# A change to a kernel

A Trainium2 kernel in raw Bass. Each change is traced through the code before it is run; then its result is given, and at the end why.

## The inputs

The reference program's inputs, by name, type and shape:

~~~text
L0_attn_x: float32 [4, 512, 128]
L0_attn_Wq: float32 [128, 128]
L0_attn_bq: float32 [128]
L0_attn_Wk: float32 [128, 128]
L0_attn_bk: float32 [128]
L0_attn_Wv: float32 [128, 128]
L0_attn_bv: float32 [128]
L0_ffn_W_enc: float32 [128, 256]
L0_ffn_b_enc: float32 [256]
L0_ffn_W_s2c: float32 [256, 64]
L0_ffn_b_s2c: float32 [64]
L0_ffn_Wr: float32 [64, 8]
L0_ffn_br: float32 [8]
L0_ffn_W1: float32 [8, 64, 128]
L0_ffn_b1: float32 [8, 128]
L0_ffn_W2: float32 [8, 128, 64]
L0_ffn_b2: float32 [8, 64]
L0_ffn_W_c2s: float32 [64, 256]
L0_ffn_b_c2s: float32 [256]
L0_ffn_W_dec: float32 [256, 128]
L0_ffn_b_dec: float32 [128]
L0_ffn_ln_g: float32 [128]
L0_ffn_ln_b: float32 [128]
~~~

## The kernel

This version passes the check below. Parts that the changes do not touch are left out, as marked.

~~~python
from contextlib import ExitStack
import concourse.bass as bass
from concourse import mybir
ALU = mybir.AluOpType
ACT = mybir.ActivationFunctionType
AX_X = mybir.AxisListType.X
F32 = mybir.dt.float32
F32R = mybir.dt.float32r
BF16 = mybir.dt.bfloat16
U32 = mybir.dt.uint32
P = 128
EPS = 1e-5
# ... lines 13 to 18 left out
):
    B, S, D = x.shape
    H = W_enc.shape[1]
    M = W_s2c.shape[1]
# ... lines 23 to 28 stand in the diff
    R_Q, R_K, R_ENC, R_C2S, R_B1 = 0, 1, 2, 2 + HC, 2 + 2 * HC
    R_S2C = R_B1 + E
    ROWS = R_S2C + 1
    x_dram = x.rearrange("b (p t) d -> b p t d", t=T)
    out_dram = out.rearrange("b (p t) d -> b p t d", t=T)
    with ExitStack() as ctx:
        def sb(name, shape, dt=F32):
            return ctx.enter_context(nc.sbuf_tensor(name, shape, dt))
        def psum(name):
            return ctx.enter_context(nc.psum_tensor(name, [P, 512], F32))
        def sem(name):
            return ctx.enter_context(nc.semaphore(name))
        ident = sb("ident", [P, P])
# ... lines 42 to 48 stand in the diff
        bv_all = sb("bv_all", [P, D])
        bias_rows = sb("bias_rows", [ROWS, P])
        bias_cols = sb("bias_cols", [P, ROWS])
        bias_half = sb("bias_half", [P, 2 * HC])
        bq_scaled = sb("bq_scaled", [P, 1])
        w_enc = sb("w_enc", [P, H])
        w_s2c_raw = sb("w_s2c_raw", [P, HC, M])
        w_s2c = sb("w_s2c", [P, HC, 2, M])
# ... lines 57 to 69 left out
        w_c2s_hi = sb("w_c2s_hi", [P, H], F32R)
        w_c2s_lo = sb("w_c2s_lo", [P, H], F32R)
        w_dec_raw = sb("w_dec_raw", [P, HC, D])
        w_dec = sb("w_dec", [P, HC, D])
# ... lines 74 to 81 left out
        x_in = sb("x_in", [P, B, T, D])
        x_mid = sb("x_mid", [P, B, T, D])
        x_out = sb("x_out", [P, B, T, D])
        xn = sb("xn", [P, 2, T, D])
# ... lines 86 to 90 left out
        prob_sum = sb("prob_sum", [P, 2, T])
        probs = sb("probs", [P, 2, T, S])
        probsT = sb("probsT", [P, 2, T, T, P])
        attn = sb("attn", [P, 2, T, D])
        hn = sb("hn", [P, 2, T, D])
        hT = sb("hT", [P, 2, S])
        spikes = sb("spikes", [P, 2, HC, S])
# ... lines 98 to 113 left out
        moe_parts = sb("moe_parts", [P, 2, S], F32R)
        spikes2 = sb("spikes2", [P, 2, HC, S])
        z1 = sb("z1", [P, 2, T, D])
        z = sb("z", [P, 2, T, D])
        zn = sb("zn", [P, 2, T, D])
        LN_X, LN_ATT, LN_MID, LN_DEC, LN_Z = range(5)
        stats = sb("stats", [P, 5, 2, T, 6])
        mean_var = sb("mean_var", [P, 5, 2, T, 2])
# ... lines 122 to 142 stand in the diff
        d_qkv = sem("d_qkv")
        d_rows = sem("d_rows")
# ... lines 145 to 153 left out
        d_out = sem("d_out")
        g_zero = sem("g_zero")
        g_const = sem("g_const")
# ... lines 157 to 169 stand in the diff
        pe_bcont = sem("pe_bcont")
        pe_bdec = sem("pe_bdec")
# ... lines 172 to 177 left out
        pe_o = sem("pe_o")
# ... lines 179 to 188 left out
        a_q = sem("a_q")
        a_k = sem("a_k")
        a_exp = sem("a_exp")
        a_pT = sem("a_pT")
        a_hT = sem("a_hT")
        a_enc = sem("a_enc")
        a_cont = sem("a_cont")
        a_e2 = sem("a_e2")
        a_h = sem("a_h")
        a_c2s = sem("a_c2s")
# ... lines 199 to 204 left out
        v_bdec = sem("v_bdec")
        v_stats = [sem(f"v_stats{n}") for n in range(5)]
        v_mv = [sem(f"v_mv{n}") for n in range(5)]
        v_xn = sem("v_xn")
# ... lines 209 to 214 stand in the diff
        v_logit = sem("v_logit")
        v_top = sem("v_top")
# ... lines 217 to 219 left out
        v_gated = sem("v_gated")
# ... lines 221 to 224 left out
        v_z1 = sem("v_z1")
        v_z = sem("v_z")
        v_zn = sem("v_zn")
        v_out = sem("v_out")
        block = ctx.enter_context(nc.Block())
        @block.sync
        def _(sp):
            def row(vec, n=1):
                return vec.rearrange("(a d) -> a d", a=n)
            sp.dma_start(x_in[:, 0], x_dram[0]).then_inc(d_x[0], 16)
            sp.dma_start(wq[:, :], Wq).then_inc(d_qkv, 16)
            sp.dma_start(bias_rows[R_Q:R_Q + 1, :], row(bq)).then_inc(d_rows, 16)
            sp.dma_start(bias_rows[R_K:R_K + 1, :], row(bk)).then_inc(d_rows, 16)
            sp.dma_start(wk[:, :], Wk).then_inc(d_qkv, 16)
            sp.dma_start(bias_rows[R_ENC:R_ENC + HC, :], row(b_enc, HC)).then_inc(d_rows, 16)
            sp.dma_start(bias_rows[R_C2S:R_C2S + HC, :], row(b_c2s, HC)).then_inc(d_rows, 16)
            sp.dma_start(bias_rows[R_B1:R_B1 + E, :], b1).then_inc(d_rows, 16)
            for half in range(2):
                sp.dma_start(bias_rows[R_S2C:R_S2C + 1, half * M:(half + 1) * M], row(b_s2c)).then_inc(d_rows, 16)
            sp.dma_start(wv[:, :], Wv).then_inc(d_qkv, 16)
            sp.dma_start(bv_all[:, :], bv.partition_broadcast(P)).then_inc(d_qkv, 16)
            sp.dma_start(x_in[:, 1], x_dram[1]).then_inc(d_x[1], 16)
            sp.dma_start(w_s2c_raw[:, :, :], W_s2c.rearrange("(c p) m -> p c m", p=P)).then_inc(d_s2c, 16)
            for half in range(2):
                sp.dma_start(w1_raw[half * M:(half + 1) * M], W1.rearrange("e m h -> m e h")).then_inc(d_w1, 16)
            sp.dma_start(w_enc[:, :], W_enc).then_inc(d_enc, 16)
            sp.dma_start(w_r[:, :], Wr).then_inc(d_router, 16)
            sp.dma_start(br_all[:, :], br.partition_broadcast(P)).then_inc(d_router, 16)
            sp.dma_start(b2_all[:, :], b2.rearrange("e m -> (e m)").partition_broadcast(P)).then_inc(d_b2, 16)
            sp.dma_start(w2[:, :, :], W2.rearrange("e h m -> h e m")).then_inc(d_w2, 16)
            sp.dma_start(w_dec_raw[:, :, :], W_dec.rearrange("(c p) d -> p c d", p=P)).then_inc(d_dec, 16)
            sp.dma_start(b_dec_row[:, :], row(b_dec)).then_inc(d_dec, 16)
            for half in range(2):
                sp.dma_start(w_c2s_raw[half * M:(half + 1) * M], W_c2s).then_inc(d_c2s, 16)
            sp.dma_start(x_in[:, 2], x_dram[2]).then_inc(d_x[2], 16)
            sp.dma_start(g_all[:, :], ln_g.partition_broadcast(P)).then_inc(d_ln, 16)
# ... lines 261 to 269 stand in the diff
            nc.gpsimd.memset(warm[:, :], 0.0).then_inc(g_warm, 1)
            nc.gpsimd.memset(minus_half[:, :], -0.5).then_inc(g_const, 1)
# ... lines 272 to 298 stand in the diff
            nc.gpsimd.memset(b_dec_stack[:, :], 0.0).then_inc(g_zero_rows, 1)
            nc.gpsimd.memset(b2_stack[:, :], 0.0).then_inc(g_zero_rows, 1)
            for e in range(E):
# ... lines 302 to 320 stand in the diff
                act.wait_ge(pe_xnT, b + 1)
                nc.scalar.activation(xnT[:, b % 2], ps_a[:, :], ACT.Identity).then_inc(a_xnT, 1)
            def q_out(b):
                act.wait_ge(pe_q, b + 1)
                nc.scalar.activation(qT[:, b % 2], ps_a[:, :], ACT.Identity, bias=bq_scaled[:, :],
                                     scale=SCALE).then_inc(a_q, 1)
            def k_out(b):
                act.wait_ge(pe_k, b + 1)
                nc.scalar.activation(kT[:, b % 2], ps_a[:, :], ACT.Identity,
                                     bias=bias_cols[:, R_K:R_K + 1]).then_inc(a_k, 1)
            def exps(b, t):
                act.wait_ge(v_max, T * b + t + 1)
                nc.scalar.activation(probs[:, b % 2, t], ps_s[t % 2][:, :], ACT.Exp, bias=neg_max[:, b % 2, t:t + 1],
                                     accum_out=prob_sum[:, b % 2, t:t + 1]).then_inc(a_exp, 1)
            def pT_out(b, t):
                act.wait_ge(pe_pT, T * b + t + 1)
                nc.scalar.activation(probsT[:, b % 2, t], ps_t[:, :].rearrange("p (k q) -> p k q", k=T),
                                     ACT.Identity).then_inc(a_pT, 1)
            def hT_out(b):
                act.wait_ge(pe_hT, b + 1)
# ... lines 341 to 347 stand in the diff
                if b == 0:
                    act.wait_ge(v_bcont, 1)
                nc.scalar.activation(cont[:, b % 2], slot(F_CONT)[:, :], ACT.Identity,
                                     bias=b_cont[:, :]).then_inc(a_cont, 1)
# ... lines 352 to 354 left out
            def relu(b, e):
                act.wait_ge(pe_h, E * b + e + 1)
                if e == 0 and b >= 1:
                    act.wait_ge(pe_y, T * b)
                nc.scalar.activation(hidden[:, e], slot(F_H + e)[:, :], ACT.Relu,
# ... lines 360 to 379 stand in the diff
            act.wait_ge(v_bias2, 3)
            q_out(0)
            xnT_out(1)
            exps(0, 0)
            pT_out(0, 0)
            q_out(1)
            exps(0, 1)
            pT_out(0, 1)
            exps(0, 2)
            k_out(1)
            pT_out(0, 2)
# ... lines 391 to 413 stand in the diff
                    pT_out(n, 1)
                relu(b, 3)
# ... lines 416 to 442 stand in the diff
                pe.wait_ge(v_xn, T * (b + 1))
                if b == 0:
                    pe.wait_ge(g_const, 2)
# ... lines 446 to 452 stand in the diff
            def project_q(b):
# ... lines 454 to 456 left out
                nc.tensor.matmul(ps_a[:, :], wq[:, :], xnT[:, b % 2], start=True, stop=True).then_inc(pe_q, 1)
            def project_k(b):
                if b >= 1:
                    pe.wait_ge(a_q, b + 1)
                nc.tensor.matmul((ps_a if b else ps_s[1])[:, :], wk[:, :], xnT[:, b % 2],
                                 start=True, stop=True).then_inc(pe_k, 1)
            def project_v(b):
                if b >= 1:
                    pe.wait_ge(a_k, b)
                for t in range(T):
                    mm = nc.tensor.matmul((ps_a if b else ps_t)[:, t * P:(t + 1) * P],
                                          xnT[:, b % 2, t * P:(t + 1) * P], wv[:, :], start=True, stop=True)
                mm.then_inc(pe_v, 1)
            def scores(b, t):
                if t == 0 and b == 0:
                    pe.wait_ge(a_q, 1)
                    pe.wait_ge(v_k0, 1)
                elif t == 0:
                    pe.wait_ge(a_k, b)
                if T * b + t >= 2:
                    pe.wait_ge(a_exp, T * b + t - 1)
                nc.tensor.matmul(ps_s[t % 2][:, :], qT[:, b % 2, t * P:(t + 1) * P], kT[:, b % 2],
                                 start=True, stop=True).then_inc(pe_s, 1)
            def turn_probs(b, t):
                pe.wait_ge(a_exp, T * b + t + 1)
                if T * b + t >= 1:
                    pe.wait_ge(a_pT, T * b + t)
                else:
                    pe.wait_ge(v_v, 1)
                for k in range(T):
                    mm = nc.tensor.transpose(ps_t[:, k * P:(k + 1) * P], probs[:, b % 2, t, k * P:(k + 1) * P],
                                             ident[:, :])
                mm.then_inc(pe_pT, 1)
            def attend(b, t):
# ... lines 491 to 507 stand in the diff
            def encode(b, c):
                pe.wait_ge(a_hT, b + 1)
# ... lines 510 to 524 stand in the diff
                mm.then_inc(pe_cont, 1)
            def route(b):
# ... lines 527 to 532 stand in the diff
                mm.then_inc(pe_logit, 1)
            def hidden_units(b, e):
                if e == 0:
# ... lines 536 to 543 stand in the diff
                    pe.wait_ge(a_h, E * b + e - 2)
                nc.tensor.matmul(slot(F_H + e)[:, :], w1_hi[:, e], cont_parts[:, b % 2], start=True, stop=False)
                nc.tensor.matmul(slot(F_H + e)[:, :], w1_lo[:, e], cont_parts[:, b % 2], start=False,
                                 stop=True).then_inc(pe_h, 1)
            def expert_out(b, t):
# ... lines 549 to 552 left out
                if t == T - 1:
                    pe.wait_ge(v_gated, T * b + 1)
                if t < T - 1:
                    pe.wait_ge(a_h, E * b + E - 2 + t)
                y = slot(F_Y + t)
                nc.tensor.matmul(y[:, :], ones_bf[:, :], b2_stack[:, :], start=True, stop=False)
                for e in range(E):
                    if t == 0:
                        pe.wait_ge(a_h, E * b + e + 1)
                    mm = nc.tensor.matmul(y[:, e * M:(e + 1) * M], hidden[:, e, t * P:(t + 1) * P], w2[:, e],
                                          start=False, stop=(e == E - 1))
                mm.then_inc(pe_y, 1)
            def turn_moe(b):
                pe.wait_ge(v_moe2, T * (b + 1))
                for t in range(T):
                    mm = nc.tensor.transpose(slot(F_MT)[:, t * P:(t + 1) * P],
                                             moe[:, b % 2, t].rearrange("p a m -> p (a m)"), ident[:, :])
# ... lines 570 to 580 stand in the diff
                if b == 0:
                    pe.wait_ge(v_bdec, 8)
                for t in range(T):
                    d = slot(F_DEC)[:, t * P:(t + 1) * P]
                    nc.tensor.matmul(d, ones_bf[:, :], b_dec_stack[:, :], start=True, stop=False)
                    for c in range(HC):
                        mm = nc.tensor.matmul(d, spikes2[:, b % 2, c, t * P:(t + 1) * P], w_dec[:, c],
                                              start=False, stop=(c == HC - 1))
                mm.then_inc(pe_dec, 1)
            turn_x(0)
            pe.wait_ge(d_rows, 16 * 7)
            nc.tensor.transpose(ps_o[:, 0:ROWS], bias_rows[:, :], ident[0:ROWS, 0:ROWS]).then_inc(pe_bias, 1)
            project_q(0)
            project_k(0)
            project_v(0)
            turn_x(1)
            scores(0, 0)
            scores(0, 1)
            project_q(1)
            turn_probs(0, 0)
            pe.wait_ge(g_s2c, 2)
            pe.wait_ge(g_const, 4)
            pe.wait_ge(v_bias, 1)
            for c in range(HC):
                mm = nc.tensor.matmul(ps_o[:, 0:1], w_s2c[:, c], ones[:, 0:1], start=(c == 0), stop=(c == HC - 1))
            mm.then_inc(pe_bcont, 1)
            scores(0, 2)
            pe.wait_ge(v_bcont, 1)
            attend(0, 0)
            turn_probs(0, 1)
            scores(0, 3)
            project_k(1)
            attend(0, 1)
            turn_probs(0, 2)
            project_v(1)
            attend(0, 2)
# ... lines 617 to 649 stand in the diff
                    scores(n, 3)
# ... lines 651 to 664 stand in the diff
                expert_out(b, 1)
                if more2:
                    turn_x(m)
                expert_out(b, 2)
                if more2:
                    project_q(m)
# ... lines 671 to 710 stand in the diff
                                        bv_all[:, :].unsqueeze(1).to_broadcast([P, T, D]), ALU.add).then_inc(v_v, 1)
            def row_max(b, t):
# ... lines 713 to 730 stand in the diff
                dve.wait_ge(v_hi, b + 1)
                nc.vector.tensor_tensor(cont_parts[M:P, b % 2], cont[M:P, b % 2],
                                        cont_parts[M:P, b % 2].bitcast(F32), ALU.subtract).then_inc(v_cont, 1)
            def router_top(b):
                i = b % 2
                dve.wait_ge(pe_logit, b + 1)
                nc.vector.tensor_tensor(logits[:, i], slot(F_LOGIT)[:, 0:T * E].rearrange("p (t e) -> p t e", t=T),
                                        br_all[:, :].unsqueeze(1).to_broadcast([P, T, E]), ALU.add).then_inc(v_logit, 1)
                dve.wait_ge(v_logit, b + 1)
                for t in range(T):
                    nc.vector.max(top[:, i, t], logits[:, i, t]).then_inc(v_top, 1)
                for t in range(T):
                    dve.wait_ge(v_top, T * b + t + 1)
                    nc.vector.max_index(top_no[:, i, t], top[:, i, t], logits[:, i, t]).then_inc(v_topno, 1)
                nc.vector.tensor_tensor(top_diff[:, i], top[:, i, :, 1], top[:, i, :, 0], ALU.subtract).then_inc(v_diff, 1)
            def router_gates(b):
# ... lines 747 to 765 left out
                nc.vector.tensor_tensor(gate[:, i], pick1[:, i], pick2[:, i], ALU.add).then_inc(v_gate, 2)
# ... lines 767 to 769 left out
            def combine(b, t):
# ... lines 771 to 775 left out
                nc.vector.tensor_tensor(gated[:, n % 2], slot(F_Y + t)[:, :].rearrange("p (e m) -> p e m", e=E),
                                        gate[:, b % 2, t].unsqueeze(2).to_broadcast([P, E, M]),
                                        ALU.mult).then_inc(v_gated, 1)
                if t >= 1:
                    double(b, t - 1)
                dve.wait_ge(v_gated, n + 1)
                nc.vector.tensor_reduce(moe[:, b % 2, t, 0], gated[:, n % 2].rearrange("p e m -> p m e"), AX_X,
                                        ALU.add).then_inc(v_moe, 1)
                if t == T - 1:
                    double(b, t)
            def split_moe(b):
                dve.wait_ge(pe_moeT, b + 1)
                nc.vector.tensor_copy(moe_parts[:, b % 2], slot(F_MT)[:, :]).then_inc(v_mhi, 1)
                dve.wait_ge(v_mhi, b + 1)
                nc.vector.tensor_tensor(moe_parts[M:P, b % 2], slot(F_MT)[M:P, :],
# ... lines 791 to 818 stand in the diff
            nc.vector.tensor_copy(bias_cols[:, :], ps_o[:, 0:ROWS]).then_inc(v_bias, 1)
            dve.wait_ge(v_bias, 1)
            nc.vector.tensor_scalar(bq_scaled[:, :], bias_cols[:, R_Q:R_Q + 1], SCALE, None, ALU.mult).then_inc(v_bias2, 1)
            nc.vector.tensor_scalar(bias_half[:, 0:HC], bias_cols[:, R_ENC:R_ENC + HC], 0.5, None,
                                    ALU.mult).then_inc(v_bias2, 1)
            nc.vector.tensor_scalar(bias_half[:, HC:2 * HC], bias_cols[:, R_C2S:R_C2S + HC], 0.5, None,
                                    ALU.mult).then_inc(v_bias2, 1)
# ... lines 826 to 828 left out
            nc.vector.tensor_scalar(kT[:, 0], ps_s[1][:, :], bias_cols[:, R_K:R_K + 1], None, ALU.add).then_inc(v_k0, 1)
            add_bv(0)
            row_max(0, 0)
            row_max(0, 1)
            dve.wait_ge(pe_bcont, 1)
            nc.vector.tensor_tensor(b_cont[:, :], ps_o[:, 0:1], bias_cols[:, R_S2C:R_S2C + 1], ALU.add).then_inc(
                v_bcont, 1)
            row_max(0, 2)
            dve.wait_ge(d_w1, 32)
            nc.vector.tensor_copy(w1_hi[:, :, :], w1_raw[:, :, :]).then_inc(v_w1, 1)
            row_max(0, 3)
            dve.wait_ge(v_w1, 1)
# ... lines 841 to 848 stand in the diff
                nc.vector.tensor_tensor(rest, row, hi, ALU.subtract).then_inc(s, 1)
                dve.wait_ge(s, base + 2)
                nc.vector.tensor_copy(mid, rest).then_inc(s, 1)
                dve.wait_ge(s, base + 3)
# ... lines 853 to 860 stand in the diff
            dve.wait_ge(g_zero_rows, 2)
# ... lines 862 to 867 stand in the diff
                if b == 1:
# ... lines 869 to 884 stand in the diff
                    nc.vector.tensor_copy(w_c2s_hi[:, :], w_c2s_raw[:, :]).then_inc(v_c2s, 1)
# ... lines 886 to 916 stand in the diff
        "L0_ffn_ln_g", "L0_ffn_ln_b"]
# ... lines 918 to 933 left out
~~~

## The check

Each version is built for the chip and then run in the instruction-level simulator with its race detector on. The run must end, and the outputs must be finite and agree with the reference within bounds. A version can fail by a data race, a semaphore race, a deadlock, NaN or inf, wrong values, a read of memory that it has not written, or a refusal by the build. The simulator fills memory that was never written with NaN and refuses most reads of bytes that still belong to an earlier tile.

## Change 1, to the kernel above

~~~diff
--- before.py
+++ after.py
@@ -23,6 +23,7 @@
     E = Wr.shape[1]
     EH = W1.shape[2]
     T = S // P
+    TH = T // 2
     HC = H // P
     assert D == P and EH == P and M == 64 and E == 8 and T * D == 512 and E * M == 512
     SCALE = float(D) ** -0.5
@@ -42,7 +43,7 @@
         ones = sb("ones", [P, P])
         ones_bf = sb("ones_bf", [P, P], BF16)
         expert_no = sb("expert_no", [P, E])
-        minus_half = sb("minus_half", [P, T])
+        minus_half = sb("minus_half", [P, TH])
         wq = sb("wq", [P, D])
         wk = sb("wk", [P, D])
         wv = sb("wv", [P, D])
@@ -122,21 +123,15 @@
         eps_term = sb("eps_term", [P, 2, T])
         var_eps = sb("var_eps", [P, 5, 2, T])
         rstd = sb("rstd", [P, 5, 2, T])
-        neg_mean = sb("neg_mean", [P, 5, 2, T])
-        shift = sb("shift", [P, 5, 2, T])
         warm = sb("warm", [P, 1])
         ps_s = [psum("ps_s0"), psum("ps_s1")]
         ps_t = psum("ps_t")
         ps_a = psum("ps_a")
         ps_o = psum("ps_o")
         ring = [psum("ps_f0"), psum("ps_f1"), psum("ps_f2")]
-        F_ENC, F_CONT, F_LOGIT, F_H = 0, HC, 1 + HC, 2 + HC
+        F_HT, F_ENC, F_MT, F_C2S, F_CONT, F_DEC, F_LOGIT, F_H = 0, (1, 3), 2, (4, 5), 6, 7, 8, 9
         F_Y = F_H + E
-        F_MT = F_Y + T
-        F_HT = F_MT + 1
-        F_C2S = F_HT + 1
-        F_DEC = F_C2S + HC
-        assert (F_DEC + 1) % 3 == 0
+        assert (F_Y + T) % 3 == 0
         def slot(product):
             return ring[product % 3]
         d_x = [sem(f"d_x{b}") for b in range(B)]
@@ -157,13 +152,9 @@
         g_s2c = sem("g_s2c")
         g_dec = sem("g_dec")
         g_zero_rows = sem("g_zero_rows")
-        g_eps = [sem(f"g_eps{n}") for n in range(5)]
-        g_shift = [sem(f"g_shift{n}") for n in range(5)]
         g_warm = sem("g_warm")
-        v_negm = [sem(f"v_negm{n}") for n in range(5)]
+        v_veps = [sem(f"v_veps{n}") for n in range(5)]
         v_k0 = sem("v_k0")
-        a_attn = sem("a_attn")
-        a_hn = sem("a_hn")
         a_warm = sem("a_warm")
         g_rstd = [sem(f"g_rstd{n}") for n in range(5)]
         pe_bias = sem("pe_bias")
@@ -209,6 +200,8 @@
         v_v = sem("v_v")
         v_max = sem("v_max")
         v_epst = sem("v_epst")
+        v_attn = sem("v_attn")
+        v_hn = sem("v_hn")
         v_mid = sem("v_mid")
         v_hi = sem("v_hi")
         v_cont = sem("v_cont")
@@ -261,9 +254,11 @@
             sp.dma_start(b_all[:, :], ln_b.partition_broadcast(P)).then_inc(d_ln, 16)
             sp.dma_start(x_in[:, 3], x_dram[3]).then_inc(d_x[3], 16)
             for b in range(B):
-                sp.wait_ge(v_out, b + 1)
-                sp.dma_start(out_dram[b], x_out[:, b]).then_inc(d_out, 16)
-            sp.wait_ge(d_out, 16 * B)
+                for h in range(2):
+                    part = slice(TH * h, TH * (h + 1))
+                    sp.wait_ge(v_out, 2 * b + h + 1)
+                    sp.dma_start(out_dram[b, :, part], x_out[:, b, part]).then_inc(d_out, 16)
+            sp.wait_ge(d_out, 16 * 2 * B)
         @block.gpsimd
         def _(pool):
             nc.gpsimd.memset(ident[:, :], 0.0).then_inc(g_zero, 1)
@@ -272,27 +267,17 @@
             pool.wait_ge(g_zero, 1)
             nc.gpsimd.affine_select(out=ident[:, :], in_=ident[:, :], compare_op=ALU.not_equal, fill=1.0, base=0,
                                     pattern=[[-1, P]], channel_multiplier=1).then_inc(g_const, 1)
-            def inverse_std(n, b):
-                i = b % 2
-                pool.wait_ge(v_mv[n], T * (b + 1))
-                variance = mean_var[:, n, i, :, 1]
-                if n == LN_ATT:
-                    pool.wait_ge(v_epst, b + 1)
-                    nc.gpsimd.tensor_tensor(var_eps[:, n, i], variance, eps_term[:, i], ALU.add).then_inc(g_eps[n], 1)
-                else:
-                    nc.gpsimd.tensor_scalar(var_eps[:, n, i], variance, EPS, None, ALU.add).then_inc(g_eps[n], 1)
-                pool.wait_ge(g_eps[n], b + 1)
-                nc.gpsimd.tensor_tensor(rstd[:, n, i], var_eps[:, n, i], minus_half[:, :], ALU.pow).then_inc(
-                    g_rstd[n], 1)
-                if n in (LN_ATT, LN_MID):
-                    pool.wait_ge(g_rstd[n], b + 1)
-                    pool.wait_ge(v_negm[n], b + 1)
-                    nc.gpsimd.tensor_tensor(shift[:, n, i], neg_mean[:, n, i], rstd[:, n, i], ALU.mult).then_inc(
-                        g_shift[n], 1)
-            inverse_std(LN_X, 0)
+            def inverse_std(n, b, h):
+                part = (slice(None), n, b % 2, slice(TH * h, TH * (h + 1)))
+                pool.wait_ge(v_veps[n], 2 * b + h + 1)
+                nc.gpsimd.tensor_tensor(rstd[part], var_eps[part], minus_half[:, :], ALU.pow).then_inc(g_rstd[n], 1)
+            pool.wait_ge(g_const, 2)
+            for h in range(2):
+                inverse_std(LN_X, 0, h)
             nc.gpsimd.memset(ones[:, :], 1.0).then_inc(g_const, 1)
             nc.gpsimd.memset(ones_bf[:, :], 1.0).then_inc(g_const, 1)
-            inverse_std(LN_X, 1)
+            for h in range(2):
+                inverse_std(LN_X, 1, h)
             pool.wait_ge(d_s2c, 16)
             for half in range(2):
                 nc.gpsimd.tensor_scalar(w_s2c[:, :, half], w_s2c_raw[:, :, :], 0.5, None, ALU.mult).then_inc(g_s2c, 1)
@@ -302,19 +287,18 @@
                 nc.gpsimd.memset(expert_no[:, e:e + 1], float(e)).then_inc(g_const, 1)
             pool.wait_ge(d_dec, 32)
             nc.gpsimd.tensor_scalar(w_dec[:, :, :], w_dec_raw[:, :, :], 0.5, None, ALU.mult).then_inc(g_dec, 1)
-            inverse_std(LN_ATT, 0)
-            inverse_std(LN_MID, 0)
-            for b in range(B):
-                if b >= 1:
-                    inverse_std(LN_DEC, b - 1)
-                    inverse_std(LN_Z, b - 1)
-                if b + 2 < B:
-                    inverse_std(LN_X, b + 2)
-                if b + 1 < B:
-                    inverse_std(LN_ATT, b + 1)
-                    inverse_std(LN_MID, b + 1)
-            inverse_std(LN_DEC, B - 1)
-            inverse_std(LN_Z, B - 1)
+            for b in range(B + 1):
+                for h in range(2 if b >= 1 else 0):
+                    inverse_std(LN_DEC, b - 1, h)
+                for h in range(2 if b >= 1 else 0):
+                    inverse_std(LN_Z, b - 1, h)
+                for h in range(2 if 2 <= b + 1 < B else 0):
+                    inverse_std(LN_X, b + 1, h)
+                if b < B:
+                    inverse_std(LN_ATT, b, 0)
+                    inverse_std(LN_MID, b, 0)
+                    inverse_std(LN_ATT, b, 1)
+                    inverse_std(LN_MID, b, 1)
         @block.scalar
         def _(act):
             def xnT_out(b):
@@ -341,7 +325,7 @@
                 nc.scalar.activation(hT[:, b % 2], slot(F_HT)[:, :], ACT.Identity).then_inc(a_hT, 1)
             def encode(b, c):
                 act.wait_ge(pe_enc, HC * b + c + 1)
-                nc.scalar.activation(spikes[:, b % 2, c], slot(F_ENC + c)[:, :], ACT.Tanh,
+                nc.scalar.activation(spikes[:, b % 2, c], slot(F_ENC[c])[:, :], ACT.Tanh,
                                      bias=bias_half[:, c:c + 1], scale=0.5).then_inc(a_enc, 1)
             def cont_out(b):
                 act.wait_ge(pe_cont, b + 1)
@@ -360,20 +344,8 @@
                                      bias=bias_cols[:, R_B1 + e:R_B1 + e + 1]).then_inc(a_h, 1)
             def spike(b, c):
                 act.wait_ge(pe_c2s, HC * b + c + 1)
-                nc.scalar.activation(spikes2[:, b % 2, c], slot(F_C2S + c)[:, :], ACT.Tanh,
+                nc.scalar.activation(spikes2[:, b % 2, c], slot(F_C2S[c])[:, :], ACT.Tanh,
                                      bias=bias_half[:, HC + c:HC + c + 1], scale=0.5).then_inc(a_c2s, 1)
-            def attn_norm(b):
-                act.wait_ge(g_shift[LN_ATT], b + 1)
-                for t in range(T):
-                    nc.scalar.activation(attn[:, b % 2, t], ps_o[:, t * P:(t + 1) * P], ACT.Identity,
-                                         bias=shift[:, LN_ATT, b % 2, t:t + 1],
-                                         scale=rstd[:, LN_ATT, b % 2, t:t + 1]).then_inc(a_attn, 1)
-            def mid_norm(b):
-                act.wait_ge(g_shift[LN_MID], b + 1)
-                for t in range(T):
-                    nc.scalar.activation(hn[:, b % 2, t], x_mid[:, b, t], ACT.Identity,
-                                         bias=shift[:, LN_MID, b % 2, t:t + 1],
-                                         scale=rstd[:, LN_MID, b % 2, t:t + 1]).then_inc(a_hn, 1)
             act.wait_ge(g_warm, 1)
             nc.scalar.activation(warm[:, :], warm[:, :], ACT.Exp).then_inc(a_warm, 1)
             xnT_out(0)
@@ -391,23 +363,20 @@
             exps(0, 3)
             pT_out(0, 3)
             exps(1, 0)
-            attn_norm(0)
-            mid_norm(0)
+            exps(1, 1)
             hT_out(0)
+            for c in range(HC):
+                encode(0, c)
+            cont_out(0)
             for b in range(B):
                 n, m = b + 1, b + 2
                 more, more2 = n < B, m < B
-                encode(b, 0)
-                encode(b, 1)
-                if more:
-                    exps(n, 1)
-                cont_out(b)
+                relu(b, 0)
                 if more:
                     pT_out(n, 0)
-                relu(b, 0)
+                relu(b, 1)
                 if more:
                     exps(n, 2)
-                relu(b, 1)
                 relu(b, 2)
                 second_exp(b)
                 if more:
@@ -416,27 +385,29 @@
                 if more:
                     exps(n, 3)
                 relu(b, 4)
+                if more:
+                    pT_out(n, 2)
                 relu(b, 5)
-                if more:
-                    pT_out(n, 2)
                 relu(b, 6)
+                if more:
+                    pT_out(n, 3)
                 relu(b, 7)
-                if more:
-                    pT_out(n, 3)
                 if more2:
                     xnT_out(m)
-                if more:
-                    attn_norm(n)
-                if more2:
                     q_out(m)
                     k_out(m)
                 if more:
-                    mid_norm(n)
                     hT_out(n)
+                    for c in range(HC):
+                        encode(n, c)
+                if more2:
+                    exps(m, 0)
                 for c in range(HC):
                     spike(b, c)
-                if more2:
-                    exps(m, 0)
+                if more:
+                    cont_out(n)
+                if more2:
+                    exps(m, 1)
         @block.tensor
         def _(pe):
             def turn_x(b):
@@ -446,7 +417,7 @@
                 elif b == 1:
                     pe.wait_ge(a_q, 1)
                 else:
-                    pe.wait_ge(v_v, b)
+                    pe.wait_ge(v_attn, T * (b - 1) + TH)
                 for t in range(T):
                     mm = nc.tensor.transpose(ps_a[:, t * P:(t + 1) * P], xn[:, b % 2, t], ident[:, :])
                 mm.then_inc(pe_xnT, 1)
@@ -491,17 +462,19 @@
                 pe.wait_ge(a_pT, T * b + t + 1)
                 if t == 0:
                     pe.wait_ge(v_v, b + 1)
-                    if b >= 1:
-                        pe.wait_ge(a_attn, T * b)
+                if t == 0 and b == 0:
+                    pe.wait_ge(a_q, 2)
+                if t == TH and b >= 1:
+                    pe.wait_ge(v_attn, T * b)
                 for k in range(T):
-                    mm = nc.tensor.matmul(ps_o[:, t * P:(t + 1) * P], probsT[:, b % 2, t, k], v[:, b % 2, k],
+                    mm = nc.tensor.matmul((ps_o if t >= TH or b == 0 else ps_a)[:, t * P:(t + 1) * P], probsT[:, b % 2, t, k], v[:, b % 2, k],
                                           start=(k == 0), stop=(k == T - 1))
-                if t == T - 1:
+                if t % TH == TH - 1:
                     mm.then_inc(pe_o, 1)
             def turn_h(b):
-                pe.wait_ge(a_hn, T * (b + 1))
+                pe.wait_ge(v_hn, T * (b + 1))
                 if b >= 1:
-                    pe.wait_ge(v_gated, T * b)
+                    pe.wait_ge(v_gated, T * b - 2)
                 for t in range(T):
                     mm = nc.tensor.transpose(slot(F_HT)[:, t * P:(t + 1) * P], hn[:, b % 2, t], ident[:, :])
                 mm.then_inc(pe_hT, 1)
@@ -510,15 +483,13 @@
                 if b == 0:
                     pe.wait_ge(d_enc, 16)
                 else:
-                    pe.wait_ge(a_c2s, HC * b - 1 + c)
-                nc.tensor.matmul(slot(F_ENC + c)[:, :], w_enc[:, c * P:(c + 1) * P], hT[:, b % 2],
+                    pe.wait_ge(v_gated, T * b - 1)
+                nc.tensor.matmul(slot(F_ENC[c])[:, :], w_enc[:, c * P:(c + 1) * P], hT[:, b % 2],
                                  start=True, stop=True).then_inc(pe_enc, 1)
             def to_cont(b):
                 pe.wait_ge(a_enc, HC * (b + 1))
                 if b == 0:
                     pe.wait_ge(g_s2c, 2)
-                else:
-                    pe.wait_ge(v_z1, T * b)
                 for c in range(HC):
                     mm = nc.tensor.matmul(slot(F_CONT)[:, :], w_s2c[:, c], spikes[:, b % 2, c],
                                           start=(c == 0), stop=(c == HC - 1))
@@ -527,6 +498,8 @@
                 pe.wait_ge(a_cont, b + 1)
                 if b == 0:
                     pe.wait_ge(d_router, 32)
+                else:
+                    pe.wait_ge(a_c2s, HC * b)
                 for t in range(T):
                     mm = nc.tensor.matmul(slot(F_LOGIT)[:, t * E:(t + 1) * E], cont[0:M, b % 2, t * P:(t + 1) * P],
                                           w_r[:, :], start=True, stop=True)
@@ -536,8 +509,8 @@
                     pe.wait_ge(v_cont, b + 1)
                     if b == 0:
                         pe.wait_ge(v_w1, 2)
-                if e == 1:
-                    pe.wait_ge(a_cont, b + 1)
+                if e == 1 and b >= 1:
+                    pe.wait_ge(v_z1, T * b)
                 if e == 2:
                     pe.wait_ge(v_logit, b + 1)
                 if e >= 3:
@@ -570,11 +543,13 @@
                 mm.then_inc(pe_moeT, 1)
             def to_spikes(b, c):
                 pe.wait_ge(v_mparts, b + 1)
+                if b + 1 < B:
+                    pe.wait_ge(a_enc, HC * (b + 1) + 1)
                 if b == 0:
                     pe.wait_ge(v_c2s, 2)
-                nc.tensor.matmul(slot(F_C2S + c)[:, :], w_c2s_hi[:, c * P:(c + 1) * P], moe_parts[:, b % 2],
+                nc.tensor.matmul(slot(F_C2S[c])[:, :], w_c2s_hi[:, c * P:(c + 1) * P], moe_parts[:, b % 2],
                                  start=True, stop=False)
-                nc.tensor.matmul(slot(F_C2S + c)[:, :], w_c2s_lo[:, c * P:(c + 1) * P], moe_parts[:, b % 2],
+                nc.tensor.matmul(slot(F_C2S[c])[:, :], w_c2s_lo[:, c * P:(c + 1) * P], moe_parts[:, b % 2],
                                  start=False, stop=True).then_inc(pe_c2s, 1)
             def decode(b):
                 pe.wait_ge(a_c2s, HC * (b + 1))
@@ -617,33 +592,30 @@
             turn_probs(0, 3)
             attend(0, 3)
             scores(1, 0)
+            scores(1, 1)
             pe.wait_ge(g_dec, 1)
             pe.wait_ge(a_pT, T)
             for c in range(HC):
                 nc.tensor.matmul(ps_t[:, 0:D], ones[:, :], w_dec[:, c], start=(c == 0), stop=False)
             nc.tensor.matmul(ps_t[:, 0:D], ones[0:1, :], b_dec_row[:, :], start=False, stop=True).then_inc(pe_bdec, 1)
             turn_h(0)
+            for c in range(HC):
+                encode(0, c)
+            to_cont(0)
+            route(0)
+            pe.wait_ge(v_bdec, 2)
             for b in range(B):
                 n, m = b + 1, b + 2
                 more, more2 = n < B, m < B
-                encode(b, 0)
-                encode(b, 1)
-                if more:
-                    scores(n, 1)
-                to_cont(b)
-                if b == 0:
-                    pe.wait_ge(v_bdec, 2)
+                hidden_units(b, 0)
                 if more:
                     turn_probs(n, 0)
-                route(b)
+                hidden_units(b, 1)
                 if more:
                     scores(n, 2)
-                hidden_units(b, 0)
-                hidden_units(b, 1)
+                hidden_units(b, 2)
                 if more:
                     attend(n, 0)
-                hidden_units(b, 2)
-                if more:
                     turn_probs(n, 1)
                 hidden_units(b, 3)
                 if more:
@@ -651,14 +623,13 @@
                 hidden_units(b, 4)
                 if more:
                     attend(n, 1)
+                    turn_probs(n, 2)
                 hidden_units(b, 5)
-                if more:
-                    turn_probs(n, 2)
                 hidden_units(b, 6)
-                hidden_units(b, 7)
                 if more:
                     attend(n, 2)
                     turn_probs(n, 3)
+                hidden_units(b, 7)
                 expert_out(b, 0)
                 if more:
                     attend(n, 3)
@@ -671,40 +642,59 @@
                 expert_out(b, 3)
                 if more2:
                     project_k(m)
+                if more:
+                    turn_h(n)
+                if more2:
+                    project_v(m)
+                if more:
+                    encode(n, 0)
                 turn_moe(b)
-                if more2:
-                    project_v(m)
-                if more:
-                    turn_h(n)
+                if more:
+                    encode(n, 1)
+                if more2:
+                    scores(m, 0)
                 for c in range(HC):
                     to_spikes(b, c)
-                if more2:
-                    scores(m, 0)
+                if more:
+                    to_cont(n)
                 decode(b)
+                if more:
+                    route(n)
+                if more2:
+                    scores(m, 1)
         @block.vector
         def _(dve):
-            def statistics(n, b, source):
-                for t in range(T):
+            def statistics(n, b, h, source):
+                tiles = range(TH * h, TH * (h + 1))
+                part = slice(TH * h, TH * (h + 1))
+                for t in tiles:
                     nc.vector.bn_stats(stats[:, n, b % 2, t], source(t)).then_inc(v_stats[n], 1)
-                for t in range(T):
+                for t in tiles:
                     dve.wait_ge(v_stats[n], T * b + t + 1)
                     nc.vector.bn_aggr(mean_var[:, n, b % 2, t], stats[:, n, b % 2, t]).then_inc(v_mv[n], 1)
-                if n in (LN_ATT, LN_MID):
-                    dve.wait_ge(v_mv[n], T * (b + 1))
-                    nc.vector.tensor_scalar(neg_mean[:, n, b % 2], mean_var[:, n, b % 2, :, 0], -1.0, None,
-                                            ALU.mult).then_inc(v_negm[n], 1)
+                dve.wait_ge(v_mv[n], T * b + TH * (h + 1))
+                if n == LN_ATT:
+                    nc.vector.tensor_tensor(var_eps[:, n, b % 2, part], mean_var[:, n, b % 2, part, 1],
+                                            eps_term[:, b % 2, part], ALU.add).then_inc(v_veps[n], 1)
+                else:
+                    nc.vector.tensor_scalar(var_eps[:, n, b % 2, part], mean_var[:, n, b % 2, part, 1], EPS, None,
+                                            ALU.add).then_inc(v_veps[n], 1)
+            def normed(n, b, h, source, result, done):
+                dve.wait_ge(g_rstd[n], 2 * b + h + 1)
+                for t in range(TH * h, TH * (h + 1)):
+                    nc.vector.tensor_scalar(result(t), source(t), mean(n, b, t), inv(n, b, t), ALU.subtract,
+                                            ALU.mult).then_inc(done, 1)
             def mean(n, b, t):
                 return mean_var[:, n, b % 2, t, 0:1]
             def inv(n, b, t):
                 return rstd[:, n, b % 2, t:t + 1]
             def x_stats(b):
                 dve.wait_ge(d_x[b], 16)
-                statistics(LN_X, b, lambda t: x_in[:, b, t])
+                for h in range(2):
+                    statistics(LN_X, b, h, lambda t: x_in[:, b, t])
             def x_norm(b):
-                dve.wait_ge(g_rstd[LN_X], b + 1)
-                for t in range(T):
-                    nc.vector.tensor_scalar(xn[:, b % 2, t], x_in[:, b, t], mean(LN_X, b, t), inv(LN_X, b, t),
-                                            ALU.subtract, ALU.mult).then_inc(v_xn, 1)
+                for h in range(2):
+                    normed(LN_X, b, h, lambda t: x_in[:, b, t], lambda t: xn[:, b % 2, t], v_xn)
             def add_bv(b):
                 dve.wait_ge(pe_v, b + 1)
                 nc.vector.tensor_tensor(v[:, b % 2], (ps_a if b else ps_t)[:, :].rearrange("p (t d) -> p t d", t=T),
@@ -713,18 +703,26 @@
                 dve.wait_ge(pe_s, T * b + t + 1)
                 nc.vector.tensor_reduce(neg_max[:, b % 2, t:t + 1], ps_s[t % 2][:, :], AX_X, ALU.max,
                                         negate=True).then_inc(v_max, 1)
-            def attn_stats(b):
-                dve.wait_ge(a_exp, T * (b + 1))
-                nc.vector.scalar_tensor_tensor(eps_term[:, b % 2], prob_sum[:, b % 2], EPS, prob_sum[:, b % 2],
-                                               ALU.mult, ALU.mult).then_inc(v_epst, 1)
-                dve.wait_ge(pe_o, b + 1)
-                statistics(LN_ATT, b, lambda t: ps_o[:, t * P:(t + 1) * P])
-            def add_attn(b):
-                dve.wait_ge(a_attn, T * (b + 1))
-                nc.vector.tensor_tensor(x_mid[:, b], attn[:, b % 2], x_in[:, b], ALU.add).then_inc(v_mid, 1)
-            def mid_stats(b):
-                dve.wait_ge(v_mid, b + 1)
-                statistics(LN_MID, b, lambda t: x_mid[:, b, t])
+            def attn_out(b, t):
+                return (ps_o if t >= TH or b == 0 else ps_a)[:, t * P:(t + 1) * P]
+            def attn_stats(b, h):
+                dve.wait_ge(a_exp, T * b + TH * (h + 1))
+                part = slice(TH * h, TH * (h + 1))
+                nc.vector.scalar_tensor_tensor(eps_term[:, b % 2, part], prob_sum[:, b % 2, part], EPS,
+                                               prob_sum[:, b % 2, part], ALU.mult, ALU.mult).then_inc(v_epst, 1)
+                dve.wait_ge(v_epst, 2 * b + h + 1)
+                dve.wait_ge(pe_o, 2 if b == 0 else 2 * b + h + 1)
+                statistics(LN_ATT, b, h, lambda t: attn_out(b, t))
+            def mid_stats(b, h):
+                normed(LN_ATT, b, h, lambda t: attn_out(b, t), lambda t: attn[:, b % 2, t], v_attn)
+                dve.wait_ge(v_attn, T * b + TH * (h + 1))
+                part = slice(TH * h, TH * (h + 1))
+                nc.vector.tensor_tensor(x_mid[:, b, part], attn[:, b % 2, part], x_in[:, b, part],
+                                        ALU.add).then_inc(v_mid, 1)
+                dve.wait_ge(v_mid, 2 * b + h + 1)
+                statistics(LN_MID, b, h, lambda t: x_mid[:, b, t])
+            def mid_norm(b, h):
+                normed(LN_MID, b, h, lambda t: x_mid[:, b, t], lambda t: hn[:, b % 2, t], v_hn)
             def split_cont(b):
                 dve.wait_ge(a_cont, b + 1)
                 nc.vector.tensor_copy(cont_parts[:, b % 2], cont[:, b % 2]).then_inc(v_hi, 1)
@@ -791,28 +789,26 @@
                                         moe_parts[M:P, b % 2].bitcast(F32), ALU.subtract).then_inc(v_mparts, 1)
             def dec_stats(b):
                 dve.wait_ge(pe_dec, b + 1)
-                statistics(LN_DEC, b, lambda t: slot(F_DEC)[:, t * P:(t + 1) * P])
-                dve.wait_ge(v_mv[LN_DEC], T * (b + 1))
+                for h in range(2):
+                    statistics(LN_DEC, b, h, lambda t: slot(F_DEC)[:, t * P:(t + 1) * P])
                 for t in range(T):
                     nc.vector.scalar_tensor_tensor(z1[:, b % 2, t], slot(F_DEC)[:, t * P:(t + 1) * P],
                                                    mean(LN_DEC, b, t), g_all[:, :], ALU.subtract,
                                                    ALU.mult).then_inc(v_z1, 1)
-            def dec_norm(b):
-                dve.wait_ge(g_rstd[LN_DEC], b + 1)
-                for t in range(T):
+            def z_stats(b, h):
+                dve.wait_ge(g_rstd[LN_DEC], 2 * b + h + 1)
+                for t in range(TH * h, TH * (h + 1)):
                     dve.wait_ge(v_z1, T * b + t + 1)
                     nc.vector.scalar_tensor_tensor(z[:, b % 2, t], z1[:, b % 2, t], inv(LN_DEC, b, t), b_all[:, :],
                                                    ALU.mult, ALU.add).then_inc(v_z, 1)
-            def z_stats(b):
-                dve.wait_ge(v_z, T * (b + 1))
-                statistics(LN_Z, b, lambda t: z[:, b % 2, t])
-            def z_norm(b):
-                dve.wait_ge(g_rstd[LN_Z], b + 1)
-                for t in range(T):
-                    nc.vector.tensor_scalar(zn[:, b % 2, t], z[:, b % 2, t], mean(LN_Z, b, t), inv(LN_Z, b, t),
-                                            ALU.subtract, ALU.mult).then_inc(v_zn, 1)
-                dve.wait_ge(v_zn, T * (b + 1))
-                nc.vector.tensor_tensor(x_out[:, b], zn[:, b % 2], x_mid[:, b], ALU.add).then_inc(v_out, 1)
+                dve.wait_ge(v_z, T * b + TH * (h + 1))
+                statistics(LN_Z, b, h, lambda t: z[:, b % 2, t])
+            def z_norm(b, h):
+                normed(LN_Z, b, h, lambda t: z[:, b % 2, t], lambda t: zn[:, b % 2, t], v_zn)
+                dve.wait_ge(v_zn, T * b + TH * (h + 1))
+                part = slice(TH * h, TH * (h + 1))
+                nc.vector.tensor_tensor(x_out[:, b, part], zn[:, b % 2, part], x_mid[:, b, part],
+                                        ALU.add).then_inc(v_out, 1)
             x_stats(0)
             x_norm(0)
             dve.wait_ge(pe_bias, 1)
@@ -841,8 +837,14 @@
             nc.vector.tensor_tensor(w1_lo[:, :, :], w1_raw[:, :, :], w1_hi[:, :, :].bitcast(F32),
                                     ALU.subtract).then_inc(v_w1, 1)
             add_bv(1)
-            attn_stats(0)
+            attn_stats(0, 0)
+            attn_stats(0, 1)
             row_max(1, 0)
+            mid_stats(0, 0)
+            mid_stats(0, 1)
+            row_max(1, 1)
+            mid_norm(0, 0)
+            mid_norm(0, 1)
             def split_row(row, rest, hi, mid, stack, s, base):
                 nc.vector.tensor_copy(hi, row).then_inc(s, 1)
                 dve.wait_ge(s, base + 1)
@@ -853,8 +855,6 @@
                 nc.vector.tensor_copy(stack[0:1], hi[0:1]).then_inc(s, 1)
                 nc.vector.tensor_copy(stack[32:33], mid[32:33]).then_inc(s, 1)
                 nc.vector.tensor_tensor(stack[64:65], rest[64:65], mid[64:65], ALU.subtract).then_inc(s, 1)
-            add_attn(0)
-            mid_stats(0)
             dve.wait_ge(pe_bdec, 1)
             nc.vector.tensor_copy(b_dec_sum[:, :], ps_t[:, 0:D]).then_inc(v_bdec, 2)
             dve.wait_ge(d_b2, 16)
@@ -862,6 +862,7 @@
             split_row(b2_all[:, :], b2_rest[:, :], b2_hi[:, :], b2_mid[:, :], b2_stack[:, :], v_b2, 0)
             dve.wait_ge(v_bdec, 2)
             split_row(b_dec_sum[:, :], b_dec_rest[:, :], b_dec_hi[:, :], b_dec_mid[:, :], b_dec_stack[:, :], v_bdec, 2)
+            split_cont(0)
             for b in range(B):
                 n, m = b + 1, b + 2
                 more, more2 = n < B, m < B
@@ -869,16 +870,9 @@
                     dve.wait_ge(d_ln, 32)
                 if b >= 1:
                     dec_stats(b - 1)
-                if more:
+                router_top(b)
+                if b >= 1 and more:
                     row_max(n, 1)
-                if b >= 1:
-                    dec_norm(b - 1)
-                split_cont(b)
-                if more:
-                    row_max(n, 2)
-                router_top(b)
-                if b >= 1:
-                    z_stats(b - 1)
                 if b == 0:
                     dve.wait_ge(d_c2s, 32)
                     dve.wait_ge(g_const, 12)
@@ -886,31 +880,46 @@
                     dve.wait_ge(v_c2s, 1)
                     nc.vector.tensor_tensor(w_c2s_lo[:, :], w_c2s_raw[:, :], w_c2s_hi[:, :].bitcast(F32),
                                             ALU.subtract).then_inc(v_c2s, 1)
+                for h in range(2 if b >= 1 else 0):
+                    z_stats(b - 1, h)
+                if more:
+                    row_max(n, 2)
+                for h in range(2 if b >= 1 else 0):
+                    z_norm(b - 1, h)
                 router_gates(b)
                 if more:
                     row_max(n, 3)
-                if b >= 1:
-                    z_norm(b - 1)
                 if more2:
                     x_stats(m)
+                if more:
+                    attn_stats(n, 0)
+                if more2:
                     x_norm(m)
+                if more:
+                    mid_stats(n, 0)
                 combine(b, 0)
                 if more:
-                    attn_stats(n)
+                    attn_stats(n, 1)
+                    mid_norm(n, 0)
                 combine(b, 1)
                 if more:
-                    add_attn(n)
-                    mid_stats(n)
+                    mid_stats(n, 1)
                 combine(b, 2)
+                if more:
+                    mid_norm(n, 1)
                 combine(b, 3)
+                if more2:
+                    add_bv(m)
                 split_moe(b)
                 if more2:
-                    add_bv(m)
                     row_max(m, 0)
+                if more:
+                    split_cont(n)
             dec_stats(B - 1)
-            dec_norm(B - 1)
-            z_stats(B - 1)
-            z_norm(B - 1)
+            for h in range(2):
+                z_stats(B - 1, h)
+            for h in range(2):
+                z_norm(B - 1, h)
 _INS = ["L0_attn_x", "L0_attn_Wq", "L0_attn_bq", "L0_attn_Wk", "L0_attn_bk", "L0_attn_Wv", "L0_attn_bv",
         "L0_ffn_W_enc", "L0_ffn_b_enc", "L0_ffn_W_s2c", "L0_ffn_b_s2c", "L0_ffn_Wr", "L0_ffn_br", "L0_ffn_W1",
         "L0_ffn_b1", "L0_ffn_W2", "L0_ffn_b2", "L0_ffn_W_c2s", "L0_ffn_b_c2s", "L0_ffn_W_dec", "L0_ffn_b_dec",
~~~

### Trace

1. Hunks in order.
- TH = T // 2; `minus_half` becomes [P, TH]; `neg_mean` and `shift` go.
- The products over `ring` are renumbered: F_HT 0, F_ENC (1, 3), F_MT 2, F_C2S (4, 5), F_CONT 6, F_DEC 7, F_LOGIT 8, F_H 9.
- Semaphores `g_eps`, `g_shift`, `v_negm`, `a_attn`, `a_hn` go; `v_veps`, `v_attn`, `v_hn` come.
- SP: output stored in halves, on `v_out`.
- Pool: `inverse_std(n, b, h)` only does the power; its call order is rewritten over range(B + 1).
- ACT: `attn_norm`, `mid_norm` removed; the loop is rotated.
- PE: new waits in `turn_x`, `attend`, `turn_h`, `encode`, `route`, `hidden_units`, `to_spikes`; `attend` uses `ps_a` for the first half from b = 1; the loop is rotated.
- DVE: `statistics` by halves with var_eps; the norms move here; new loop order.

2. Constants. T * D == 512 and D == P = 128 give T = 4, TH = 2. E = 8, so F_Y = 17 and F_Y + T = 21, divisible by 3. HC is 2, as F_ENC has two entries. `x_dram[3]` is loaded, so B is at least 4.

3. Ring banks, one trip with n = b + 1: hidden 0..7 use r0 r1 r2 r0 r1 r2 r0 r1; expert_out 0..3 use r2 r0 r1 r2; then turn_h r0, encode 0 r1, turn_moe r2, encode 1 r0, to_spikes r1 and r2, to_cont r0, decode r1, route r2. Is each earlier reader awaited?
turn_h(n) waits `v_gated, T * b - 2` with its b = n, which is combine 1 of the old batch, the reader of r0. encode(n, 0) waits for combine 2, reader of r1. encode(n, 1) follows `a_hT`. to_spikes 0 waits a_enc >= HC * (b + 1) + 1, the read of encode 0; to_spikes 1 has `v_mparts`. to_cont has both `a_enc`, decode and route have `a_c2s`. hidden 0 follows `v_cont`, hidden 1 waits v_z1 >= T * b, hidden 2 waits `v_logit`. expert_out 0..2 wait a_h at 8b + 6, 7, 8, matching hidden 5, 6, 7. Every bank is handed over; this closes.

4. `ps_a` and `ps_o`. attend(1, 0) writes `ps_a` after v_v >= 2, so add_bv(1) has read it. turn_x(2) then waits `v_attn, T * (b - 1) + TH` = 6, the normalised first half of batch 1. attend(1, 2) writes `ps_o` after v_attn >= 4, the last reader of batch 0. For b = 0 both halves share `ps_o`, and `dve.wait_ge(pe_o, 2 if b == 0 else 2 * b + h + 1)` waits for the full bank. No conflict there.

5. Pool opening. `pool.wait_ge(g_const, 2)` needs the `minus_half` memset and the affine_select, both already issued on Pool, so it is met. It also makes `minus_half` complete before the power. X(0) and X(1) each take two halves: DVE's x_stats(0) gives v_veps[X] 1 and 2, and Pool gives g_rstd[X] 1 and 2. x_stats(1) is on line 826 to 828, left out, or thereabouts; the X(1) halves bring g_rstd[X] to 4.

6. Pool loop, b = 0: DEC, Z and X are skipped (2 <= 1 is false), then ATT(0,0), MID(0,0), ATT(0,1), MID(0,1). DVE: attn_stats(0,0) and (0,1) give v_veps[ATT] 2; mid_stats(0,0) waits g_rstd[ATT] 1 and then gives v_veps[MID] 1; mid_stats(0,1) waits g_rstd[ATT] 2, which Pool gives after MID(0,0). mid_norm(0,0) and (0,1) then find g_rstd[MID] 1 and 2. The prologue runs through.

7. Pool loop, b = 1: the first call is inverse_std(LN_DEC, 0, 0), whose line is `pool.wait_ge(v_veps[n], 2 * b + h + 1)`, that is v_veps[DEC] >= 1. After it come DEC(0,1), Z(0,0), Z(0,1), and only then X(2,0), X(2,1), ATT(1,0). Does DVE deliver DEC(0) before it needs X(2)?

8. DVE loop, b = 0: n = 1, m = 2, more2 true. `if b >= 1: dec_stats(b - 1)` is skipped. router_top(0), the w_c2s split, row_max(1,2), router_gates(0), row_max(1,3), x_stats(2), attn_stats(1,0), then x_norm(2). That calls normed(LN_X, 2, 0, ...), which opens with `dve.wait_ge(g_rstd[n], 2 * b + h + 1)`: g_rstd[X] >= 5. The value is 4 from X(0) and X(1), and 5 comes only from Pool's X(2,0).

9. Who else could raise v_veps[DEC]? Only `statistics` with n == LN_DEC, called only in dec_stats. dec_stats(0) stands at the start of DVE's trip b = 1, after x_norm(2) in DVE's own stream. So Pool waits for DVE's dec_stats(0), and DVE waits for Pool's X(2,0), which is behind that wait. The big-picture page of the Trainium skill gives each engine its own instruction stream and program counter, so neither passes its wait.
The old order confirms the shift: its trip b = 0 did X(2), ATT(1), MID(1), and only trip 1 did DEC(0). The new list pairs DEC(b - 1) ahead of X(b + 1) and ATT(b), one batch too early.

10. Does something else fail before this? PE in trip 0 gets through hidden_units, as v_cont, v_logit and a_h come from work ahead of x_norm(2). attend(1, 2) needs v_attn 4, given in step 6. It then stops at expert_out(0, 3), which needs v_gated 1 from combine(0,0), after x_norm(2), or at a wait of turn_x(2) behind it. ACT then starves at xnT_out(2). SP waits v_out 1, given in DVE's trip 1. All engines stop.

11. Earlier races: var_eps and mean_var are indexed by b % 2 and nothing in trip 0 reuses a slot before its reader is passed by the g_rstd waits. row_max(1, 1) in the prologue has scores(1, 1), which waits a_exp 4, so ps_s[1] is free. scores(1, 2) in trip 0 waits a_exp 5, the read of ps_s[0]. Operands are legal: Pool touches only SBUF, and the DVE norms take one PSUM tensor. DVE `statistics` has waited v_mv before var_eps, and v_epst before eps_term. No earlier fault shows.

12. Ranking: the cycle of steps 7 to 9 holds on every schedule, as both waits sit in fixed streams and B >= 4 makes more2 true in trip 0. The run is expected to stop with DVE at g_rstd[LN_X] >= 5 and Pool at v_veps[LN_DEC] >= 1: a deadlock.

Verdict before the run: it deadlocks (chance of passing: 3 in 100).

### Result

The version deadlocked.

~~~text
DeadlockException: Deadlock detected!
simulate(): machine quiescent with 41 timeline(s) still parked — deadlock:
  core 0 I-1425: parked on SemWait { wait: SyncWait { sync_type: semaphore, id: 129, ant_name: Some("g_rstd0"), wait_mode: sem_ge_imm, wait_value: Some(5), wait_reg: None }, receive_overhead_ns: 7 }
  core 0 I-142: parked on SemWait { wait: SyncWait { sync_type: semaphore, id: 125, ant_name: Some("v_veps3"), wait_mode: sem_ge_imm, wait_value: Some(1), wait_reg: None }, receive_overhead_ns: 35 }
[cut]
~~~

## Trying a fix

Steps 7 to 9 found it: DVE is parked at `g_rstd0` >= 5 in `x_norm(2)`, Pool at `v_veps3` >= 1 in DEC(0). The rest is cut. Pool must serve DEC and Z of batch b - 2 before X(b + 1), and run one trip more.

~~~diff
--- before.py
+++ after.py
@@ -288,9 +288,9 @@
             pool.wait_ge(d_dec, 32)
             nc.gpsimd.tensor_scalar(w_dec[:, :, :], w_dec_raw[:, :, :], 0.5, None, ALU.mult).then_inc(g_dec, 1)
-            for b in range(B + 1):
-                for h in range(2 if b >= 1 else 0):
-                    inverse_std(LN_DEC, b - 1, h)
-                for h in range(2 if b >= 1 else 0):
-                    inverse_std(LN_Z, b - 1, h)
+            for b in range(B + 2):
+                for h in range(2 if b >= 2 else 0):
+                    inverse_std(LN_DEC, b - 2, h)
+                for h in range(2 if b >= 2 else 0):
+                    inverse_std(LN_Z, b - 2, h)
                 for h in range(2 if 2 <= b + 1 < B else 0):
                     inverse_std(LN_X, b + 1, h)
~~~

Pool now runs ATT/MID(0), X(2), ATT/MID(1), DEC(0), Z(0), X(3), ATT/MID(2), and so on, the order in which DVE fills `var_eps`. `range(B + 2)` keeps DEC and Z of batch B - 1, and every half still runs once. The risk is a race or a second wait cycle in the rotated PE, ACT and DVE loops, which the first deadlock hid. The printed bank and buffer handovers agree, so a pass is likely. Chance of passing: 87 in 100.

The patched version passed the check.

The pass bears out the forecast: no wait cycle, race or wrong value remains in this check. The patched version was not run on a chip. It cures the fault by putting Pool's calls in DVE's order; no semaphore, wait or added ordering between instructions comes in, and the half-batch norms and rotated loops of change 1 stay. Nothing of the change is given up, and the printed lines show no other place to mend.

## Why change 1 failed

The deciding rule, from the code and the message, is that each wait sits ahead of the increment the other needs. Before the change, `inverse_std(LN_ATT, 0)` and `inverse_std(LN_MID, 0)` stood ahead of the loop, and trip b paired DEC(b - 1) with X(b + 2) and ATT(b + 1). A chip would hang too (not run): the Trainium skill gives each engine its own instruction stream, and its page on hangs lists unsatisfiable semaphore waits as a cause.

The trace in hindsight. The verdict before the run was right, and steps 7 to 9 decided it. Step 10 is false where it says PE stops at expert_out(0, 3) "or at a wait of turn_x(2) behind it". In PE's loop `turn_x(m)` comes after `expert_out(b, 1)`, ahead of `expert_out(b, 3)`; turn_x(2) needs v_xn >= 12, which the parked x_norm(2) cannot supply, so expert_out(0, 3) is not reached. The verdict does not rest on this. Step 5 placed x_stats(1) in left-out lines; Pool parked in DEC(0), past both X(1) halves, which settles that doubt. The trace named no second fault, and the patched version passed with only Pool's loop changed.

To carry over. When a helper engine's work list is reordered across batches, write its waits beside the producing engine's own order, the first and the last loop trips included, and check that no wait needs an increment the producer issues only after consuming a later entry of that list.
